# A change to a kernel

A Trainium2 kernel in Tile for eight cores. Each change is traced through the code before it is run; then its result is given, and at the end why.

## The inputs

From the reference program:

~~~python
kernel_name = 'mk_adj_ffn_d1_adj_r2_56a2d4'
~~~

The reference program's inputs, by name, type and shape, before any split over the cores:

~~~text
x: bfloat16 [8, 1024, 128]
adj: bfloat16 [8, 1024, 1024]
nodemask: bfloat16 [8, 1024]
L0_gnn_weight: bfloat16 [5, 128, 128]
L0_gnn_w_ih: bfloat16 [384, 128]
L0_gnn_w_hh: bfloat16 [384, 128]
L0_gnn_b_ih: bfloat16 [384]
L0_gnn_b_hh: bfloat16 [384]
L0_ffn_Wr: bfloat16 [128, 8]
L0_ffn_br: bfloat16 [8]
L0_ffn_W1: bfloat16 [8, 128, 256]
L0_ffn_b1: bfloat16 [8, 256]
L0_ffn_W2: bfloat16 [8, 256, 128]
L0_ffn_b2: bfloat16 [8, 128]
L0_ffn_gamma: bfloat16 [128]
L0_ffn_beta: bfloat16 [128]
~~~

## The kernel

This version passes the check below.

~~~python
import math
from concourse import bass, mybir
from concourse.kernels.custom_comms.operand import get_peer_info
from concourse.libnrt import PhysicalAddress, logical_to_physical_core_id
from concourse.masks import make_identity
ACT = mybir.ActivationFunctionType
ALU = mybir.AluOpType
AX = mybir.AxisListType
ENG = mybir.EngineType
BF = mybir.dt.bfloat16
F32 = mybir.dt.float32
U32 = mybir.dt.uint32
P = 128
N = 1024
NB = 8
NC = 4
CW = 256
E = 8
L = 5
CORES = [list(range(8))]
LN_EPS = 1e-5
EXP_LN_SET = "natural_log_exp_and_others"
ORDER = """
    ag.0A gr.0 r.0 a.31 ag.2V gz.0 z.0 hz.1 ag.1V a.03 gr.1 r.1 gz.1 t.0 zh.0V u.0 hr.2 z.1 t.1 a.23 gr.2
    a.13 zc.0 a.33 u.1 hr.3 nn.0 v.0 hz.2 r.2 zc.1 gz.2 ag.3A nn.1 h.0 z.2 m.0+ t.2 ms.0A+ hz.3 zh.1G v.1
    u.2 gr.3 hr.0+ gz.3 h.1 zh.2G r.3 a.02+ z.3 t.3 m.1+ zc.2 nn.2 ms.1A+ u.3 v.2 a.01+ zc.3 a.00+ nn.3 h.2
    v.3 zh.3G hz.0+ xp+ h.3 xa+ x+ ya+ hr.1+ a.10+ m.2+ ms.2A+ a.12+ a.11+ m.3+ a.20+ a.21+ ms.3A+ a.30+
    a.32+ a.22+
""".split()
FIRST = """
    ag.0A hr.1 cv.3 hr.0 hz.0 gr.0 ag.1A cv.2 gz.0 cv.1 gr.1 f.0 hz.1 r.0 gz.1 t.0 f.1 z.0 f.2 zh.0G f.3
    zc.0 r.1 u.0 t.1 z.1 u.1 zc.1 nn.0 nn.1 zh.1G hr.2 v.0 ag.2A h.0 v.1 h.1 ag.3A hr.3 gr.2 m.0+ hz.3 r.2
    gr.3 hz.2 ms.0V+ t.2 r.3 gz.2 t.3 gz.3 z.2 m.1+ u.2 xp+ z.3 zc.2 a.00+ hr.0+ zh.2G zh.3G ms.1A+ hr.1+
    a.10+ nn.2 a.12+ a.02+ u.3 v.2 nn.3 zc.3 h.2 a.11+ xa+ m.2+ hz.0+ ms.2A+ v.3 a.01+ h.3 x+ m.3+ ya+
    ms.3A+ a.21+ a.20+ a.30+ a.32+ a.22+
""".split()
LAST = """
    ag.0A ag.2V gr.0 a.31 r.0 ag.1V gz.0 z.0 t.0 hz.1 u.0 a.23 gr.1 zc.0 gz.1 a.33 r.1 t.1 zm.0V a.03 zh.0G
    hr.2 z.1 gr.2 nn.0 a.13 zc.1 hz.2 gz.2 r.2 ag.3A hr.3 gr.3 z.2 v.0 zx.0G u.1 t.2 hz.3 zh.1G h.0 zx.1G
    nn.1 gz.3 u.2 zm.1G zc.2 r.3 zh.2V t.3 zm.2G z.3 zc.3 u.3 v.1 zh.3V zx.2G nn.2 zx.3G ce.0 sq.01A sq.00A
    h.1 zm.3V nn.3 v.2 v.3 h.2 tl ce.1 h.3 sq.11V ce.2 sq.21A ce.3 sq.20A sq.10V sq.30V sq.31A
""".split()
def input_shard_spec():
    shard = ("core_a", "core_b", "hbm")
    return {
        "x": (shard, None, None),
        "adj": (shard, None, None),
        "nodemask": (shard, None),
    }
def chip_core(arm, rank):
    logical = arm.logical - arm.logical % 8 + rank
    return PhysicalAddress.from_phys(logical_to_physical_core_id(logical, arm.node_id_4), node_id=arm.node_id_4)
def send(nc, cc, arm, c, every, mine, out_v):
    rank = arm.logical % 8
    if rank:
        to = get_peer_info(arm.pa, chip_core(arm, 0))
        cc.remote_dma(
            every[:, rank, :], mine, remote_sem=cc.sems[c],
            pid=to.peer_pid, routing_id=to.peer_routing_id, dma_engine_mask=to.peer_dma_mask,
        )
        return
    cc.wait_entry_barrier(synchronizes=[every[:]])
    nc.sync.dma_start(out_v[c][:, 0], mine)
    inc = sum(bin(get_peer_info(chip_core(arm, r), arm.pa).peer_dma_mask).count("1") for r in range(1, 8))
    cc.wait_inc(cc.sems[c], inc, acquire=[every[:]])
    nc.sync.dma_start(out_v[c][:, 1:], every[:, 1:])
def kernel(tc, ins, outs):
    nc = tc.nc
    out = outs[0]
    mm = nc.tensor.matmul
    V = nc.vector
    S = nc.scalar
    G = nc.gpsimd
    with (
        tc.sbuf_pool(name="const", bufs=1) as const,
        tc.sbuf_pool(name="work", bufs=2) as work,
        tc.psum_pool(name="psum", bufs=1) as psum,
    ):
        def ps(tag, shape, dt=F32):
            return psum.tile(shape, dt, name="ps" + tag, tag=tag, bufs=2)
        S.preload_act_table_set(EXP_LN_SET)
        load = nc.sync.dma_start
        xs = [const.tile([P, 2, 2, P], BF, name=f"xs{u}") for u in range(2)]
        for u in range(2):
            load(xs[u][:], ins["x"][0].rearrange("(c p b) d -> p c b d", c=NC, b=2)[:, 2 * u : 2 * u + 2])
        pieces = [(b, b + 2, j, j + 1) for j in range(2) for b in range(0, NB, 2)]
        adj = [const.tile([P, hi - lo, (jh - jl) * 512], BF, name=f"adj{lo}{jl}") for lo, hi, jl, jh in pieces]
        amat = [const.tile([P, hi - lo, (jh - jl) * 512], BF, name=f"amat{lo}{jl}") for lo, hi, jl, jh in pieces]
        half = {
            (b, j): amat[i][:, b - lo, (j - jl) * 512 : (j - jl + 1) * 512]
            for i, (lo, hi, jl, jh) in enumerate(pieces) for b in range(lo, hi) for j in range(jl, jh)
        }
        adj_src = ins["adj"][0].rearrange("(b p) j -> p b j", p=P)
        def load_adj(i):
            lo, hi, jl, jh = pieces[i]
            load(adj[i][:], adj_src[:, lo:hi, jl * 512 : jh * 512])
        wg = [const.tile([P, P], BF, name=f"wg{l}") for l in range(L)]
        wih = const.tile([P, 3, P], BF, name="wih")
        whh = const.tile([P, 3, P], BF, name="whh")
        bias_rows = const.tile([6, P], BF, name="bias_rows")
        load(wg[0][:], ins["L0_gnn_weight"][0])
        load_adj(0)
        load(whh[:], ins["L0_gnn_w_hh"].rearrange("(p g) d -> p g d", g=3))
        load_adj(1)
        load(wih[:], ins["L0_gnn_w_ih"].rearrange("(p g) d -> p g d", g=3))
        load_adj(2)
        load_adj(3)
        load(bias_rows[0:3, :], ins["L0_gnn_b_ih"].rearrange("(g c) -> g c", c=P))
        load(bias_rows[3:6, :], ins["L0_gnn_b_hh"].rearrange("(g c) -> g c", c=P))
        for i in range(4, 8):
            load_adj(i)
        for l in range(1, L):
            load(wg[l][:], ins["L0_gnn_weight"][l])
        rows = const.tile([1, 2 * P + E], BF, name="rows")
        load(rows[:, 0:P], ins["L0_ffn_gamma"][:].unsqueeze(0))
        load(rows[:, P : 2 * P], ins["L0_ffn_beta"][:].unsqueeze(0))
        load(rows[:, 2 * P :], ins["L0_ffn_br"][:].unsqueeze(0))
        wr = const.tile([P, E], BF, name="wr")
        load(wr[:], ins["L0_ffn_Wr"][:, :])
        b1r = const.tile([E, 2, P], BF, name="b1r")
        load(b1r[:], ins["L0_ffn_b1"].rearrange("e (g f) -> e g f", f=P))
        b2r = const.tile([E, P], BF, name="b2r")
        load(b2r[:], ins["L0_ffn_b2"][:, :])
        maskT = const.tile([P, N], BF, name="maskT")
        load(maskT[:], ins["nodemask"][:, :].broadcast_to([P, N]))
        w1 = const.tile([P, E, 2 * P], BF, name="w1")
        load(w1[:], ins["L0_ffn_W1"].rearrange("e d f -> d e f"))
        w2 = const.tile([P, E, 2, P], BF, name="w2")
        load(w2[:], ins["L0_ffn_W2"].rearrange("e (g f) d -> f e g d", f=P))
        warm_src = const.tile([P, 512], BF, name="warm_src")
        V.memset(warm_src[:], 0.0)
        ident = const.tile([P, P], BF, name="ident")
        make_identity(nc, ident[:])
        cr = const.tile([P, P + E], BF, name="cr")
        eps = const.tile([P, 1], F32, name="eps")
        V.memset(eps[:], LN_EPS)
        ones_row = const.tile([1, P], BF, name="ones_row")
        V.memset(ones_row[:], 1.0)
        ones = const.tile([P, P], BF, name="ones")
        G.memset(ones[:], 1.0)
        neghalf = const.tile([P, 4], F32, name="neghalf")
        G.memset(neghalf[:], -0.5)
        iota = const.tile([E, 1], F32, name="iota")
        G.iota(iota[:], pattern=[[0, 1]], base=0, channel_multiplier=1, allow_small_or_imprecise_dtypes=True)
        xT = const.tile([P, NC, CW], BF, name="xT")
        hT = [work.tile([P, CW], BF, name=f"hT{c}") for c in range(NC)]
        wihT = const.tile([P, 3, P], BF, name="wihT")
        whhT = const.tile([P, 3, P], BF, name="whhT")
        bias = const.tile([P, 6], F32, name="bias")
        brz = const.tile([P, 2], F32, name="brz")
        b1T = const.tile([P, 2, E], F32, name="b1T")
        gb = const.tile([P, 2 * P], BF, name="gb")
        def warm(n, tag="M"):
            pw = ps(tag, [P, 512])
            for i in range(n):
                mm(pw[:], lhsT=warm_src[:, 0:P], rhs=warm_src[:], start=True, stop=True)
        late = []
        def late_weights():
            pc = ps("M", [P, 2 * E + E + 2 * P])
            for g in range(2):
                mm(pc[:, g * E : (g + 1) * E], lhsT=b1r[:, g, :], rhs=ident[0:E, 0:E], start=True, stop=True)
            mm(pc[:, 2 * E : 3 * E], lhsT=cr[:, 0:P], rhs=wr[:], start=True, stop=True)
            mm(pc[:, 3 * E :], lhsT=ones_row[:], rhs=rows[:, 0 : 2 * P], start=True, stop=True)
            late.append(pc)
        def late_weights_out():
            (pc,) = late
            S.copy(gb[:], pc[:, 3 * E :])
            S.copy(b1T[:].rearrange("p g e -> p (g e)"), pc[:, 0 : 2 * E])
            S.mul(cr[:, P:], pc[:, 2 * E : 3 * E], 1.0 / N)
        x1T = [const.tile([P, CW], BF, name=f"x1T{c}") for c in range(NC)]
        hm = [None] * NC
        mcols = [maskT[:, c * CW : (c + 1) * CW] for c in range(NC)]
        def message(l, c, h):
            pm = ps("M", [P, 2, P])
            for k in range(2):
                mm(pm[:, k, :], lhsT=h[:, k * P : (k + 1) * P], rhs=wg[l][:], start=True, stop=True)
            return pm
        def copy(engine, dst, src):
            if engine == "V":
                V.tensor_copy(dst, src)
            else:
                S.copy(dst, src)
        def message_out(engine, c, pm):
            ms = work.tile([P, 2, P], BF, name=f"ms{c}")
            copy(engine, ms[:], pm[:])
            return ms
        class Aggregate:
            def __init__(self):
                self.bank = [None, None]
                self.left = [16, 16]
            def add(self, q, c, ms, width=1, ks=(0, 1)):
                j = q // 2
                lo = q % 2 * CW
                if self.bank[j] is None:
                    self.bank[j] = ps("A", [P, 512])
                for k in ks:
                    self.left[j] -= width
                    mm(
                        self.bank[j][:, lo : lo + width * CW], lhsT=ms[:, k, :],
                        rhs=half[2 * c + k, j][:, lo : lo + width * CW],
                        start=(self.left[j] == 16 - width), stop=(self.left[j] == 0), skip_group_check=True,
                    )
            def out(self, engine, q):
                a = work.tile([P, CW], BF, name=f"ag{q}")
                copy(engine, a[:], self.bank[q // 2][:, q % 2 * CW : (q % 2 + 1) * CW])
                return a
        def gate_h(bank, g0, g1, h):
            mm(bank[:, 0, :], lhsT=whhT[:, g0, :], rhs=h[:], start=True, stop=False, skip_group_check=True)
            if g1 is not None:
                mm(bank[:, 1, :], lhsT=whhT[:, g1, :], rhs=h[:], start=False, stop=False, skip_group_check=True)
        def gate_i(bank, i, g, ag, stop):
            mm(bank[:, i, :], lhsT=wihT[:, g, :], rhs=ag[:], start=False, stop=stop, skip_group_check=True)
        def sig(name, src, g):
            r = work.tile([P, CW], BF, name=name)
            S.activation(r[:], src, ACT.Sigmoid, bias=brz[:, g : g + 1])
            return r
        def product(engine, name, a, b):
            o = work.tile([P, CW], BF, name=name)
            (V if engine == "V" else G).tensor_tensor(o[:], a, b, op=ALU.mult)
            return o
        def reset_term(c, prn, r):
            t = work.tile([P, CW], BF, name=f"t{c}")
            V.scalar_tensor_tensor(t[:], prn[:, 1, :], bias[:, 5:6], r[:], op0=ALU.add, op1=ALU.mult)
            return t
        def candidate(c, pzi, t):
            t2 = work.tile([P, CW], BF, name=f"t2{c}")
            V.tensor_tensor(t2[:], pzi[:, 1, :], t[:], op=ALU.add)
            return t2
        def tanh(c, t2):
            nn = work.tile([P, CW], BF, name=f"nn{c}")
            S.activation(nn[:], t2[:], ACT.Tanh, bias=bias[:, 2:3])
            return nn
        def complement(c, z):
            zc = work.tile([P, CW], BF, name=f"zc{c}")
            V.tensor_scalar(zc[:], z[:], -1.0, 1.0, op0=ALU.mult, op1=ALU.add)
            return zc
        w2c = const.tile([P, E, 2, P], BF, name="w2c")
        b2c = const.tile([E, P], BF, name="b2c")
        groups = [(0, 3), (3, 6), (6, 8)]
        means = []
        def experts_mean(l):
            lo, hi = groups[l]
            nm = const.tile([P, 2 * (hi - lo)], F32, name=f"nm{l}")
            V.tensor_reduce(nm[:], w2[:, lo:hi].rearrange("f e g d -> f (e g) d"), axis=AX.X, op=ALU.add)
            V.tensor_scalar(nm[:], nm[:], 1.0 / P, None, op0=ALU.mult)
            means.append(nm)
        def experts_centre(l):
            lo, hi = groups[l]
            G.tensor_tensor(
                w2c[:, lo:hi].rearrange("f e g d -> f (e g) d"),
                w2[:, lo:hi].rearrange("f e g d -> f (e g) d"),
                means[l][:].unsqueeze(2).broadcast_to([P, 2 * (hi - lo), P]), op=ALU.subtract,
            )
        def b2_centre():
            nb = work.tile([E, 1], F32, name="nb")
            V.tensor_reduce(nb[:], b2r[:], axis=AX.X, op=ALU.add)
            V.tensor_scalar(nb[:], nb[:], -1.0 / P, None, op0=ALU.mult)
            V.tensor_scalar(b2c[:], b2r[:], nb[:], None, op0=ALU.add)
        xcn = [const.tile([P, 2, P], BF, name=f"xcn{c}") for c in range(NC)]
        lgt = const.tile([P, NC, 2, E], F32, name="lgt")
        mvx = const.tile([P, NC, 2, 2], F32, name="mvx")
        rstd = const.tile([P, NC, 2], F32, name="rstd")
        x1v = [t[:].rearrange("d (p b) -> d b p", b=2) for t in x1T]
        pxn = [None] * NC
        def ln2_center(c):
            pxn[c] = ps("M" if c < 2 else "A", [P, 2, P + E])
            for b in range(2):
                mm(pxn[c][:, b, :], lhsT=x1v[c][:, b, :], rhs=cr[:], start=True, stop=True)
        pending = []
        def ln2_square(c, blocks, on_dve):
            for b in blocks:
                if on_dve:
                    st = const.tile([P, 6], F32, name=f"stx{c}{b}")
                    V.bn_stats(st[:], pxn[c][:, b, 0:P])
                    pending.append((mvx[:, c, b, :], st))
                else:
                    junk = work.tile([P, P], BF, name="junk")
                    S.activation(
                        junk[:], pxn[c][:, b, 0:P], ACT.Square, scale=P**-0.5, accum_out=mvx[:, c, b, 1:2]
                    )
        def ln2_logit(c):
            V.tensor_copy(lgt[:, c], pxn[c][:, :, P:])
        def ln2_out(c):
            S.copy(xcn[c][:], pxn[c][:, :, 0:P])
        ordered = tc.manual_schedule(engines={ENG.PE, ENG.Activation, ENG.DVE, ENG.Pool})
        ordered.__enter__()
        def convert(i):
            V.tensor_scalar(amat[i][:], adj[i][:], 0.0, None, op0=ALU.not_equal)
        def token_slots(t):
            return t.rearrange("d (p b) -> d b p", b=2)
        def transposed(src, tag):
            px = ps(tag, [P, 2, CW])
            for i in range(2):
                for b in range(2):
                    mm(token_slots(px[:, i, :])[:, b, :], lhsT=src[:, i, b, :], rhs=ident[:], start=True, stop=True)
            return px
        def gate_weights(src):
            pt = ps("RZ", [P, 3 * P])
            for g in range(3):
                mm(
                    pt[:].rearrange("d (p g) -> d g p", g=3)[:, g, :], lhsT=src[:, g, :], rhs=ident[:],
                    start=True, stop=True,
                )
            return pt
        stx = [const.tile([P, 2, 2, 6], F32, name=f"st0{u}") for u in range(2)]
        mv0 = [const.tile([P, 2, 2, 2], F32, name=f"mv0{u}") for u in range(2)]
        rs0 = [const.tile([P, 2, 2], F32, name=f"rs0{u}") for u in range(2)]
        dg0 = [const.tile([P, 2, 2, P], BF, name=f"dg0{u}") for u in range(2)]
        nm0 = [const.tile([P, 2, 2, 2], BF, name=f"nmean0{u}") for u in range(2)]
        blocks = [(i, b) for i in range(2) for b in range(2)]
        def x_stats(u):
            for i, b in blocks:
                V.bn_stats(stx[u][:, i, b, :], xs[u][:, i, b, :])
        def x_aggr(u):
            for i, b in blocks:
                V.bn_aggr(mv0[u][:, i, b, :], stx[u][:, i, b, :])
            ln0 = work.tile([P, 2, 2], F32, name="ln0")
            S.activation(ln0[:], mv0[u][:, :, :, 1], ACT.Ln, bias=eps[:])
            S.activation(rs0[u][:], ln0[:], ACT.Exp, scale=-0.5)
        def x_scale(u):
            for i, b in blocks:
                V.tensor_scalar(dg0[u][:, i, b, :], ident[:], rs0[u][:, i, b : b + 1], None, op0=ALU.mult)
        def x_mean(u):
            mean = mv0[u][:, :, :, 0]
            V.tensor_scalar(nm0[u][:, 0], mean, -1.0, None, op0=ALU.mult)
            V.scalar_tensor_tensor(nm0[u][:, 1], mean, -1.0, nm0[u][:, 0], op0=ALU.mult, op1=ALU.subtract)
        def x_normal(u):
            px = ps("IH", [P, 2, CW])
            for i, b in blocks:
                terms = [nm0[u][:, k, i, b : b + 1].broadcast_to([P, P]) for k in range(2)] + [xs[u][:, i, b, :]]
                for n, term in enumerate(terms):
                    mm(
                        token_slots(px[:, i, :])[:, b, :], lhsT=term, rhs=dg0[u][:, i, b, :],
                        start=(n == 0), stop=(n == 2), skip_group_check=True,
                    )
            return px
        warm(10)
        h = {0: hT}
        ms = {0: [None] * NC}
        aggs = {0: Aggregate()}
        bank_rn = {}
        bank_zi = {}
        def gates_h(l, c):
            bank_rn[l, c] = ps("RZ", [P, 2, CW])
            gate_h(bank_rn[l, c], 0, 2, h[l][c])
        def gates_hz(l, c):
            bank_zi[l, c] = ps("IH", [P, 2, CW])
            gate_h(bank_zi[l, c], 1, None, h[l][c])
        def first_aggregate(j, c, ks=(0, 1)):
            aggs[0].add(2 * j, c, ms[0][c], 2, ks)
        x_stats(0)
        x_aggr(0)
        x_mean(0)
        x_stats(1)
        x_aggr(1)
        x_scale(0)
        x_mean(1)
        convert(0)
        x_scale(1)
        px = x_normal(0)
        for i in range(2):
            S.copy(hT[i][:], px[:, i, :])
        pt = [gate_weights(whh)]
        for c in range(2):
            ms[0][c] = message_out("A", c, message(0, c, hT[c]))
        px = x_normal(1)
        pt.append(gate_weights(wih))
        V.tensor_copy(hT[2][:], px[:, 0, :])
        S.copy(hT[3][:], px[:, 1, :])
        first_aggregate(0, 0)
        S.copy(whhT[:].rearrange("d g c -> d (g c)"), pt[0][:])
        convert(1)
        for c in range(2, 4):
            ms[0][c] = message_out("A", c, message(0, c, hT[c]))
        first_aggregate(0, 1)
        pb = ps("M", [P, 6])
        mm(pb[:], lhsT=bias_rows[:], rhs=ident[0:6, 0:6], start=True, stop=True)
        S.preload_act_table(ACT.Sigmoid)
        for c in range(2, 4):
            convert(c)
            first_aggregate(0, c)
        V.tensor_copy(bias[:], pb[:])
        V.tensor_tensor(brz[:], bias[:, 0:2], bias[:, 3:5], op=ALU.add)
        V.tensor_copy(wihT[:].rearrange("d g c -> d (g c)"), pt[1][:])
        convert(4)
        V.tensor_scalar(cr[:, 0:P], ident[:], -1.0 / P, None, op0=ALU.add)
        def masked(c):
            hm[c] = product("G", f"hm{c}", h[L - 1][c][:], mcols[c])
        def step(l, kind, c, q, engine):
            last = l == L - 1
            if kind == "tl":
                S.preload_act_table_set(EXP_LN_SET)
            elif kind == "ce":
                ln2_center(c)
            elif kind == "sq":
                ln2_square(c, (q,), engine == "V")
            elif kind == "m":
                value["m", l, c] = message(l, c, h[l][c])
            elif kind == "ms":
                ms.setdefault(l, [None] * NC)[c] = message_out(engine, c, value["m", l, c])
            elif kind == "a":
                aggs.setdefault(l, Aggregate()).add(q, c, ms[l][c])
            elif kind == "f":
                first_aggregate(1, c)
            elif kind == "cv":
                convert(4 + c)
            elif kind == "hr":
                gates_h(l, c)
            elif kind == "hz":
                gates_hz(l, c)
            elif kind == "ag":
                value["ag", c] = aggs[l].out(engine, c)
            elif kind == "gr":
                gate_i(bank_rn[l, c], 0, 0, value["ag", c], True)
            elif kind == "gz":
                gate_i(bank_zi[l, c], 0, 1, value["ag", c], False)
                gate_i(bank_zi[l, c], 1, 2, value["ag", c], True)
            elif kind == "r":
                value["r", c] = sig(f"r{c}", bank_rn[l, c][:, 0, :], 0)
            elif kind == "z":
                value["z", c] = sig(f"z{c}", bank_zi[l, c][:, 0, :], 1)
            elif kind == "zh":
                value["zh", c] = product(engine, f"zh{c}", value["z", c][:], (hm if last else h[l])[c][:])
                if l == L - 2 and c == 3:
                    masked(0)
                    masked(1)
            elif kind == "zx":
                zx = work.tile([P, CW], BF, name=f"zx{c}")
                (V if engine == "V" else G).tensor_tensor(zx[:], value["zh", c][:], xT[:, c, :], op=ALU.add)
                value["zh", c] = zx
            elif kind == "zm":
                value["zc", c] = product(engine, f"zcm{c}", value["zc", c][:], mcols[c])
            elif kind == "t":
                value["t", c] = reset_term(c, bank_rn[l, c], value["r", c])
            elif kind == "u":
                value["u", c] = candidate(c, bank_zi[l, c], value["t", c])
            elif kind == "nn":
                value["nn", c] = tanh(c, value["u", c])
            elif kind == "zc":
                value["zc", c] = complement(c, value["z", c])
            elif kind == "v":
                value["v", c] = product("V", f"v{c}", value["zc", c][:], value["nn", c][:])
            elif kind == "h":
                dst = x1T[c] if last else work.tile([P, CW], BF, name=f"hT{c}")
                V.tensor_tensor(dst[:], value["v", c][:], value["zh", c][:], op=ALU.add)
                h.setdefault(l + 1, [None] * NC)[c] = dst
                if l == L - 2 and c == 3:
                    masked(2)
                    masked(3)
            elif kind == "x":
                if last:
                    b2_centre()
                else:
                    experts_mean(l - 1)
            elif kind == "ya":
                if not last:
                    experts_centre(l - 1)
            elif kind == "xp":
                if l == 1:
                    late_weights()
                elif l < 4:
                    value["xp"] = transposed(xs[l - 2], "M")
            elif kind == "xa":
                if l == 1:
                    late_weights_out()
                elif l < 4:
                    S.copy(xT[:, 2 * l - 4 : 2 * l - 2, :], value["xp"][:])
        value = {}
        queue = []
        def parse(word):
            kind, _, place = word.rstrip("+-").partition(".")
            engine = place[-1] if place[-1:] in ("A", "V", "G") else None
            c, q = ([int(d) for d in place.rstrip("AVG")] + [0, 0])[:2]
            return kind, c, q, engine
        for word in FIRST:
            step(word.count("+"), *parse(word))
        for i, word in enumerate(ORDER):
            ahead = word.count("+") - word.count("-")
            kind, c, q, engine = parse(word)
            for l in range(1, L):
                at = (l - ahead, i)
                if (1, 0) <= at < (L - 1, 0):
                    queue.append((at, l, kind, c, q, engine))
        queue.sort(key=lambda item: item[0])
        for _, *item in queue:
            step(*item)
        for word in LAST:
            step(L - 1, *parse(word))
        for dst, st in pending:
            V.bn_aggr(dst, st[:])
        x1b = [const.tile([P, 4, P], BF, name=f"x1b{q}") for q in range(2)]
        px1 = []
        for q in range(2):
            px = ps("IH", [P, 4, P], BF)
            for i in range(2):
                for b in range(2):
                    nc.tensor.transpose(px[:, 2 * i + b, :], x1v[2 * q + i][:, b, :], ident[:])
            px1.append(px)
        def x1_natural(q):
            V.tensor_tensor(x1b[q][:], px1[q][:], gb[:, P:].unsqueeze(1).broadcast_to([P, 4, P]), op=ALU.add)
        lnv = work.tile([P, NC * 2], F32, name="lnv")
        S.activation(lnv[:], mvx[:, :, :, 1].rearrange("p c b -> p (c b)"), ACT.Ln, bias=eps[:])
        S.activation(rstd[:].rearrange("p c b -> p (c b)"), lnv[:], ACT.Exp, scale=-0.5)
        for c in range(NC):
            ln2_logit(c)
        x1_natural(0)
        prod = work.tile([P, NC * 2, E], BF, name="prod")
        V.tensor_tensor(
            prod[:], lgt[:].rearrange("p c b e -> p (c b) e"),
            rstd[:].rearrange("p c b -> p (c b)").unsqueeze(2).broadcast_to([P, NC * 2, E]), op=ALU.mult,
        )
        warm(2, "RZ")
        pl = ps("RZ", [P, E])
        mm(pl[:], lhsT=ones_row[:], rhs=rows[:, 2 * P :], start=True, stop=False)
        for i in range(2 * NC):
            mm(pl[:], lhsT=ones[:], rhs=prod[:, i, :], start=False, stop=(i == 2 * NC - 1))
        dg = [const.tile([P, 2, P], BF, name=f"dg{c}") for c in range(NC)]
        xn2T = [const.tile([P, 2, CW], BF, name=f"xn2T{q}") for q in range(2)]
        def diagonal(c):
            eng = G if c == 3 else V
            for b in range(2):
                eng.tensor_scalar(dg[c][:, b, :], ident[:], rstd[:, c, b : b + 1], None, op0=ALU.mult)
        def normal(q):
            pn = ps("RZ", [P, 2, CW])
            for i in range(2):
                for b in range(2):
                    c = 2 * q + i
                    mm(
                        pn[:, i, b * P : (b + 1) * P], lhsT=xcn[c][:, b, :], rhs=dg[c][:, b, :],
                        start=True, stop=True,
                    )
            S.copy(xn2T[q][:], pn[:])
        for c in range(NC):
            ln2_out(c)
        diagonal(3)
        x1_natural(1)
        diagonal(0)
        nmx = work.tile([P, 1], F32, name="nmx")
        V.tensor_reduce(nmx[:], pl[:], axis=AX.X, op=ALU.max, negate=True)
        ex = work.tile([P, E], F32, name="ex")
        sm = work.tile([P, 1], F32, name="sm")
        S.activation(ex[:], pl[:], ACT.Exp, bias=nmx[:], accum_out=sm[:])
        S.preload_act_table(ACT.Gelu)
        ri = work.tile([P, 1], F32, name="ri")
        V.reciprocal(ri[:], sm[:])
        rw = work.tile([P, E], F32, name="rw")
        V.tensor_scalar(rw[:], ex[:], ri[:], None, op0=ALU.mult)
        rwall = work.tile([P, 8, E], F32, name="rwall")
        with tc.collective(replica_groups=CORES, shared_outs=[rwall[:]], sems=1) as cc:
            inc = cc.remote_dma_broadcast_einops(rwall[:], rw[:], remote_sem=cc.sems[0], repeat="R p f -> S p R f")
            cc.wait_inc(cc.sems[0], inc, acquire=[rwall[:]])
        cap = float(math.ceil(8 * N * 1.25 / E)) / N
        rwc = work.tile([P, E], F32, name="rwc")
        diagonal(1)
        V.tensor_scalar(rwc[:], rw[:], cap, None, op0=ALU.mult)
        diagonal(2)
        warm(4)
        normal(0)
        normal(1)
        warm(2)
        every = [const.tile([P, 8, CW], BF, name=f"every{c}") for c in range(NC)]
        sends = tc.collective(replica_groups=CORES, shared_outs=[t[:] for t in every], sems=NC)
        cs = sends.__enter__()
        tot = work.tile([P, E], F32, name="tot")
        V.tensor_reduce(tot[:], rwall[:].rearrange("p r e -> p e r"), axis=AX.X, op=ALU.add)
        sc = work.tile([P, E], F32, name="sc")
        V.reciprocal(sc[:], tot[:])
        ss = work.tile([P, E], F32, name="ss")
        V.scalar_tensor_tensor(ss[:], sc[:], 1.0 / cap, rwc[:], op0=ALU.min, op1=ALU.mult)
        top = work.tile([P, 8], F32, name="top")
        V.max(top[:], ss[:])
        idx = work.tile([P, 8], U32, name="idx")
        V.max_index(idx[:], top[:], ss[:])
        sh = work.tile([P, E], F32, name="sh")
        V.tensor_scalar(sh[:], top[:], top[:, 0:1], None, op0=ALU.subtract)
        th = work.tile([P, E], F32, name="th")
        S.activation(th[:], sh[:], ACT.Tanh, scale=0.5)
        def expert(engine, k):
            return nc.values_load(
                idx[0:1, k : k + 1], engines=[engine], min_val=0, max_val=E - 1,
                skip_runtime_bounds_check_because="max_index of a row of 8 values is within 0..7",
            )
        e_pe = [expert(ENG.PE, 0), None]
        e_ac = [expert(ENG.Activation, k) for k in range(2)]
        e_dv = [expert(ENG.DVE, 0), None]
        dn = work.tile([P, E], F32, name="dn")
        V.tensor_scalar(dn[:], th[:], -1.0, 1.0, op0=ALU.mult, op1=ALU.add)
        idf = work.tile([E, 2], F32, name="idf")
        V.tensor_copy(idf[:], idx[0:E, 0:2])
        V.reciprocal(dn[:], dn[:])
        hot = work.tile([E, 2], F32, name="hot")
        V.tensor_tensor(hot[:], idf[:], iota[:].broadcast_to([E, 2]), op=ALU.is_equal)
        ex2 = work.tile([P, E], F32, name="ex2")
        sm2 = work.tile([P, 1], F32, name="sm2")
        V.scalar_tensor_tensor(ex2[:], th[:], 1.0, dn[:], op0=ALU.add, op1=ALU.mult, accum_out=sm2[:])
        ri2 = work.tile([P, 1], F32, name="ri2")
        V.reciprocal(ri2[:], sm2[:])
        df = work.tile([P, 1], F32, name="df")
        V.tensor_scalar(df[:], ex2[:, 0:1], ex2[:, 1:2], ri2[:], op0=ALU.subtract, op1=ALU.mult)
        e_dv[1] = expert(ENG.DVE, 1)
        mix = work.tile([E, 2], F32, name="mix")
        V.tensor_scalar(mix[:, 0:1], hot[:, 0:1], hot[:, 1:2], 0.5, op0=ALU.subtract, op1=ALU.mult)
        V.tensor_scalar(mix[:, 1:2], hot[:, 0:1], hot[:, 1:2], 0.5, op0=ALU.add, op1=ALU.mult)
        hid = [const.tile([P, 4, 512], BF, name=f"hid{q}") for q in range(2)]
        pf = [[], []]
        def first(q, n):
            k, f = n // 2, n % 2
            if e_pe[k] is None:
                e_pe[k] = expert(ENG.PE, k)
            p1 = ps((("RZ", "IH"), ("A", "M"))[q][f] if (q, n) != (1, 3) else "RZ", [P, 512])
            mm(
                p1[:],
                lhsT=w1[:, bass.ds(e_pe[k], 1), f * P : (f + 1) * P].rearrange("p o f -> p (o f)"),
                rhs=xn2T[q][:].rearrange("p i q -> p (i q)"), start=True, stop=True,
            )
            pf[q].append(p1)
        for n in range(4):
            first(0, n)
        for n in range(3):
            first(1, n)
        def gelu(c, n):
            q, lo = c // 2, (c % 2) * CW
            k, f = n // 2, n % 2
            S.activation(
                hid[q][:, n, lo : lo + CW], pf[q][n][:, lo : lo + CW], ACT.Gelu,
                bias=b1T[:, f, bass.ds(e_ac[k], 1)],
            )
        t2w = work.tile([P, 1], F32, name="t2w")
        for n in range(2):
            gelu(0, n)
        S.activation(t2w[:], df[:], ACT.Tanh, scale=0.5)
        for n in range(2, 4):
            gelu(0, n)
        for n in range(4):
            gelu(1, n)
        tw = work.tile([P, 2], F32, name="tw")
        V.tensor_scalar(tw[:, 0:1], t2w[:], 0.5, 0.5, op0=ALU.mult, op1=ALU.add)
        V.tensor_scalar(tw[:, 1:2], t2w[:], -0.5, 0.5, op0=ALU.mult, op1=ALU.add)
        wcol = work.tile([E, 1], BF, name="wcol")
        V.tensor_scalar(wcol[:], mix[:, 0:1], t2w[0:E, :], mix[:, 1:2], op0=ALU.mult, op1=ALU.add)
        w2s = []
        for k in range(2):
            wk = work.tile([P, 2, P], BF, name=f"w2s{k}")
            V.tensor_scalar(
                wk[:].unsqueeze(1), w2c[:, bass.ds(e_dv[k], 1), :, :], tw[:, k : k + 1], None, op0=ALU.mult
            )
            w2s.append(wk)
        py = [None] * NC
        def second(c):
            q, lo = c // 2, (c % 2) * CW
            py[c] = ps(("M", "IH", "RZ", "IH")[c], [P, 2, P])
            for b in range(2):
                mm(
                    py[c][:, b, :], lhsT=dg[c][:, b, :], rhs=xcn[c][:, b, :],
                    start=(b == 0), stop=False, skip_group_check=True,
                )
            for b in range(2):
                mm(
                    py[c][:, b, :], lhsT=wcol[:].broadcast_to([E, P]), rhs=b2c[:],
                    start=False, stop=False, skip_group_check=True,
                )
            for n in range(4):
                for b in range(2):
                    mm(
                        py[c][:, b, :], lhsT=hid[q][:, n, lo + b * P : lo + (b + 1) * P],
                        rhs=w2s[n // 2][:, n % 2, :], start=False, stop=(n == 3), skip_group_check=True,
                    )
        out_v = out.rearrange("r (c p b) d -> c p r (b d)", c=NC, b=2)
        r3 = [None] * NC
        def ln3(c, o):
            if o is not None:
                yn = work.tile([P, 2, P], BF, name="yn")
                for b in range(2):
                    V.scalar_tensor_tensor(
                        yn[:, b, :], py[o][:, b, :], r3[o][:, b : b + 1], gb[:, 0:P], op0=ALU.mult, op1=ALU.mult
                    )
            if c is not None:
                st = work.tile([P, 2, 6], F32, name="st")
                mv = work.tile([P, 2, 2], F32, name="mv")
                V.bn_stats(st[:, 0, :], py[c][:, 0, :])
            if o is not None:
                fin = work.tile([P, 2, P], BF, name=f"fin{o}")
                V.tensor_tensor(fin[:], yn[:], x1b[o // 2][:, o % 2 * 2 : o % 2 * 2 + 2, :], op=ALU.add)
            if c is not None:
                V.bn_stats(st[:, 1, :], py[c][:, 1, :])
                for b in range(2):
                    V.bn_aggr(mv[:, b, :], st[:, b, :])
                r3[c] = work.tile([P, 2], F32, name="r3")
                ve = work.tile([P, 2], F32, name="ve")
                V.tensor_scalar(ve[:], mv[:, :, 1], LN_EPS, None, op0=ALU.add)
            if o is not None:
                flat = fin[:].rearrange("p b d -> p (b d)")
                for arm in tc.SwitchCoreId([ENG.Pool, ENG.SP]):
                    send(nc, cs, arm, o, every[o], flat, out_v)
            if c is not None:
                G.tensor_tensor(r3[c][:], ve[:], neghalf[:, 0:2], op=ALU.pow)
        second(0)
        ln3(0, None)
        first(1, 3)
        for n in range(4):
            gelu(2, n)
        second(1)
        ln3(1, None)
        for n in range(4):
            gelu(3, n)
        second(2)
        ln3(2, 0)
        second(3)
        ln3(3, 1)
        ln3(None, 2)
        ln3(None, 3)
        sends.__exit__(None, None, None)
        ordered.__exit__(None, None, None)
~~~

## The check

Each version is built for the chip and then run in the instruction-level simulator with its race detector on. The run must end, and the outputs must be finite and agree with the reference within bounds. A version can fail by a data race, a semaphore race, a deadlock, NaN or inf, wrong values, a read of memory that it has not written, or a refusal by the build. The simulator fills memory that was never written with NaN and refuses most reads of bytes that still belong to an earlier tile. Tile gives a tile its slot at its first write; tiles of one tag take their slots in the order in which the code first writes them, while other ready work may be reordered; a deadlock over slots is found when the kernel is built.

## Change 1, to the kernel above

~~~diff
--- before.py
+++ after.py
@@ -304,33 +304,40 @@
             return pt
         stx = [const.tile([P, 2, 2, 6], F32, name=f"st0{u}") for u in range(2)]
         mv0 = [const.tile([P, 2, 2, 2], F32, name=f"mv0{u}") for u in range(2)]
-        rs0 = [const.tile([P, 2, 2], F32, name=f"rs0{u}") for u in range(2)]
+        rs0 = [const.tile([P, 2, 2], BF, name=f"rs0{u}") for u in range(2)]
         dg0 = [const.tile([P, 2, 2, P], BF, name=f"dg0{u}") for u in range(2)]
         nm0 = [const.tile([P, 2, 2, 2], BF, name=f"nmean0{u}") for u in range(2)]
         blocks = [(i, b) for i in range(2) for b in range(2)]
-        def x_stats(u):
+        def x_stats(u, blocks=blocks):
             for i, b in blocks:
                 V.bn_stats(stx[u][:, i, b, :], xs[u][:, i, b, :])
         def x_aggr(u):
             for i, b in blocks:
                 V.bn_aggr(mv0[u][:, i, b, :], stx[u][:, i, b, :])
+        def x_rstd(u, between=lambda: None):
             ln0 = work.tile([P, 2, 2], F32, name="ln0")
             S.activation(ln0[:], mv0[u][:, :, :, 1], ACT.Ln, bias=eps[:])
+            between()
             S.activation(rs0[u][:], ln0[:], ACT.Exp, scale=-0.5)
         def x_scale(u):
-            for i, b in blocks:
-                V.tensor_scalar(dg0[u][:, i, b, :], ident[:], rs0[u][:, i, b : b + 1], None, op0=ALU.mult)
-        def x_mean(u):
+            V.tensor_tensor(
+                dg0[u][:].rearrange("p i b q -> p (i b) q"), ident[:].unsqueeze(1).broadcast_to([P, 4, P]),
+                rs0[u][:].rearrange("p i b -> p (i b)").unsqueeze(2).broadcast_to([P, 4, P]), op=ALU.mult,
+            )
+        def x_mean(u, k):
             mean = mv0[u][:, :, :, 0]
-            V.tensor_scalar(nm0[u][:, 0], mean, -1.0, None, op0=ALU.mult)
-            V.scalar_tensor_tensor(nm0[u][:, 1], mean, -1.0, nm0[u][:, 0], op0=ALU.mult, op1=ALU.subtract)
-        def x_normal(u):
-            px = ps("IH", [P, 2, CW])
-            for i, b in blocks:
+            if k == 0:
+                V.tensor_scalar(nm0[u][:, 0], mean, -1.0, None, op0=ALU.mult)
+            else:
+                V.scalar_tensor_tensor(nm0[u][:, 1], mean, -1.0, nm0[u][:, 0], op0=ALU.mult, op1=ALU.subtract)
+        def x_normal(c, tag):
+            u, i = c // 2, c % 2
+            px = ps(tag, [P, CW])
+            for b in range(2):
                 terms = [nm0[u][:, k, i, b : b + 1].broadcast_to([P, P]) for k in range(2)] + [xs[u][:, i, b, :]]
                 for n, term in enumerate(terms):
                     mm(
-                        token_slots(px[:, i, :])[:, b, :], lhsT=term, rhs=dg0[u][:, i, b, :],
+                        token_slots(px[:])[:, b, :], lhsT=term, rhs=dg0[u][:, i, b, :],
                         start=(n == 0), stop=(n == 2), skip_group_check=True,
                     )
             return px
@@ -350,29 +357,35 @@
             aggs[0].add(2 * j, c, ms[0][c], 2, ks)
         x_stats(0)
         x_aggr(0)
-        x_mean(0)
-        x_stats(1)
+        x_rstd(0)
+        x_stats(1, blocks[:1])
+        x_mean(0, 0)
+        x_stats(1, blocks[1:2])
+        x_mean(0, 1)
+        x_stats(1, blocks[2:3])
+        x_scale(0)
+        x_stats(1, blocks[3:])
         x_aggr(1)
-        x_scale(0)
-        x_mean(1)
+        x_mean(1, 0)
         convert(0)
+        x_mean(1, 1)
+        px = [x_normal(c, "IH") for c in range(2)]
+        x_rstd(1, lambda: S.copy(hT[0][:], px[0][:]))
         x_scale(1)
-        px = x_normal(0)
-        for i in range(2):
-            S.copy(hT[i][:], px[:, i, :])
+        S.copy(hT[1][:], px[1][:])
         pt = [gate_weights(whh)]
         for c in range(2):
             ms[0][c] = message_out("A", c, message(0, c, hT[c]))
-        px = x_normal(1)
+        px += [x_normal(2, "A"), x_normal(3, "IH")]
+        first_aggregate(0, 0)
         pt.append(gate_weights(wih))
-        V.tensor_copy(hT[2][:], px[:, 0, :])
-        S.copy(hT[3][:], px[:, 1, :])
-        first_aggregate(0, 0)
+        V.tensor_copy(hT[2][:], px[2][:])
+        S.copy(hT[3][:], px[3][:])
+        convert(1)
+        first_aggregate(0, 1)
         S.copy(whhT[:].rearrange("d g c -> d (g c)"), pt[0][:])
-        convert(1)
         for c in range(2, 4):
             ms[0][c] = message_out("A", c, message(0, c, hT[c]))
-        first_aggregate(0, 1)
         pb = ps("M", [P, 6])
         mm(pb[:], lhsT=bias_rows[:], rhs=ident[0:6, 0:6], start=True, stop=True)
         S.preload_act_table(ACT.Sigmoid)
~~~

### Trace

1. Diff order.
 - `rs0` goes from F32 to BF, shape [P, 2, 2].
 - `x_stats` gains a `blocks` argument with a default.
 - `x_aggr` loses its Ln/Exp tail; a new `x_rstd(u, between)` holds it, with `ln0` from `work`.
 - `x_scale` turns four `tensor_scalar` calls into one `tensor_tensor` on [P, 4, P].
 - `x_mean` is split by `k`.
 - `x_normal(c, tag)` makes one [P, CW] PSUM tile per chunk instead of [P, 2, CW] per pair.
 - The prologue is reordered. Chunks 0, 1 and 3 use tag `IH` and chunk 2 uses tag `A`. `first_aggregate(0, 0)`, `first_aggregate(0, 1)` and `convert(1)` move.

2. Does a bf16 `rs0` lose accuracy? Before, the fp32 rstd was multiplied by `ident` (1.0 or 0.0) and written to `dg0`, which is BF. Now `S.activation(rs0[u][:], ...)` rounds to bf16, and 1.0 times that value is exactly representable. The diagonal therefore carries one rounding of the same number in both versions. Off the diagonal, 0 times a finite value is 0. Nothing else in the printed code reads `rs0`. The numbers do not change.

3. Shapes in `x_scale`. `dg0[u][:].rearrange("p i b q -> p (i b) q")` on a contiguous [P, 2, 2, P] gives steps 128 and 1, counts 4 and 128. `ident[:].unsqueeze(1).broadcast_to([P, 4, P])` has steps 0 and 1. `rs0` flattened to [P, 4] and broadcast on the last axis has steps 1 and 0. Row (i, b) column q gets ident[p, q]·rs0[p, i, b], as the loop did. Each operand has a partition dim and two free dims, which fits the three 3-D patterns that the Trainium skill's page on DVE scalar operands gives for the tensor_tensor layout. Both inputs start at partition 0, so its quadrant hazard between two SBUF inputs does not arise.

4. Is every name bound in time? `def x_stats(u, blocks=blocks)` takes its default after `blocks = [(i, b) ...]`, so it is bound. The calls for u=1 use `blocks[:1]`, `[1:2]`, `[2:3]`, `[3:]`: all four entries once, before `x_aggr(1)`. The lambda reads `px[0]` when `between()` runs inside `x_rstd(1, ...)`, and by then `px = [x_normal(c, "IH") for c in range(2)]` has executed. `px += [x_normal(2, "A"), x_normal(3, "IH")]` gives indices 2 and 3, the ones copied to `hT[2]` and `hT[3]`.

5. Are the means written before being read? `x_mean(0, 0)` writes `nm0[0][:, 0]` and `x_mean(0, 1)` reads it to form the remainder −mean − nm0, in that order on DVE. For u=1, `x_mean(1, 0)`, `convert(0)`, `x_mean(1, 1)` keep the same order and follow `x_aggr(1)`. The dependencies within DVE are on named tiles, which Tile tracks and synchronises. Both halves exist before `x_normal(0)`, and for u=1 before `x_normal(2)`.

6. Matmuls of `x_normal`. For c=0: u=0, i=0; c=1: u=0, i=1; c=3: u=1, i=1. This matches the old mapping of `px[:, i, :]` to `hT[2u+i]`. `token_slots(px[:])` gives [P, 2, 128] with element step 2. For b=0, n=0 starts, n=1 and 2 add. Then b=1, n=0 starts and clears the bits of the whole bank. Does that damage b=0? Its group is already complete; the Trainium skill's PSUM page says only bits are cleared, not data, and b=1 writes the other interleaved columns. The b=0 values stand.

7. PSUM slots of `IH`, two buffers: px0 takes one, px1 the other, px3 reuses the slot of px0, then `hz.0` needs px1's and `hz.1` px3's. px0 is freed by the lambda's copy to `hT[0]`, px1 by the copy to `hT[1]`, px3 by `S.copy(hT[3][:], px[3][:])`. All three precede, on Activation, anything that needs the `hz` results. The banks total four tags of two, eight, as before; the smaller tile does not enlarge a tag.

8. Tag `A`: px2 takes slot 0, the j=0 bank of `aggs[0]` takes slot 1 at `first_aggregate(0, 0)`, and the j=1 bank at `f.0` must wait for px2. px2's only reader is `V.tensor_copy(hT[2][:], px[2][:])`, far ahead of `f.0`. The layer-1 bank then waits on a layer-0 bank as before. No held slot lacks a later release.

9. Could the in-order queues close a cycle?
 - Activation runs Ln0, Exp0, Ln1, copy hT0, Exp1, copy hT1, two message copies, copy hT3, copy whhT, two message copies.
 - PE runs x_normal 0 and 1, whh gates, messages 0 and 1, x_normal 2 and 3, aggregate 0, wih gates, aggregate 1, messages 2 and 3.
 - DVE runs the stats and means, `x_scale(0)`, `x_aggr(1)`, `convert(0)`, `x_scale(1)`, copy hT2, `convert(1)`.

 Exp1 waits behind copy hT0, which needs x_normal(0), which needs `x_scale(0)` and Exp0: all earlier. `x_scale(1)` needs Exp1, and x_normal(2) needs `x_scale(1)`. `convert(1)` waits behind copy hT2, which needs x_normal(2), ahead of aggregate 1 on PE. Every edge points backward, so there is no cycle.

10. The remaining tags on that path. `M`: warm, message 0, message 1, message 2, message 3, then `pb`. Message 1 reuses the finished warm slot and message 2 that of message 0, already copied by Activation. `RZ`: two gate tiles; the first is released by the `whhT` copy, the second by the `wihT` copy, both ahead of the layer-0 gates that need those weights anyway.

11. The aggregate's flags. Each `first_aggregate` does two matmuls of width 2, so `left[0]` goes 16→14 (start) →12, then 10, 8, 6, 4, 2, 0 (stop). The c order is still 0, 1, 2, 3. `amat[0]` and `amat[1]` are written by `convert(0)` and `convert(1)`, traced before the matmuls that read them.

12. Activation tables: a copy now sits between Ln1 and Exp1. The Trainium skill's ScalarE page says copy is in every set and that exp and ln share the preloaded set, so no function lacks its entry. `ln0` is made twice in a two-buffer pool. Banks read at the same time (px2 by DVE, px3 by Activation) are in different slots, so they do not collide.

13. Weighing: no fault was found on any schedule. The riskiest new access is px2 in tag `A`, shared with the aggregate banks; `V.tensor_copy(hT[2][:], px[2][:])` closes it before `f.0` asks for the slot. The forecast is that the version passes. The remaining doubt lies in builder checks not visible here.

Verdict before the run: it passes the check (chance of passing: 92 in 100).

### Result

The version passed the check.

## Why change 1 passed

A near version read memory that it had not written, or went out of bounds:

~~~text
concourse.bass_interp.WorkerFailure: Worker process crashed during simulation: 1 (exit code 1), 2 (exit code 1), 3 (exit code 1), 4 (exit code 1), 5 (exit code 1), 6 (exit code 1), 7 (exit code 1), 8 (exit code 1)
Worker 1 raised RuntimeError: Attempt to read data for sbuf tensor rs01_214 (id: 76) accessed memory that's uninitialized
(The other workers' errors are in this exception's `raised`, and on stderr.)
~~~

From that version to this one:

~~~diff
--- before.py
+++ after.py
@@ -370,7 +370,7 @@
         convert(0)
         x_mean(1, 1)
-        x_scale(1)
         px = [x_normal(c, "IH") for c in range(2)]
         x_rstd(1, lambda: S.copy(hT[0][:], px[0][:]))
+        x_scale(1)
         S.copy(hT[1][:], px[1][:])
         pt = [gate_weights(whh)]
@@ -382,7 +382,7 @@
         V.tensor_copy(hT[2][:], px[2][:])
         S.copy(hT[3][:], px[3][:])
+        convert(1)
         first_aggregate(0, 1)
         S.copy(whhT[:].rearrange("d g c -> d (g c)"), pt[0][:])
-        convert(1)
         for c in range(2, 4):
             ms[0][c] = message_out("A", c, message(0, c, hT[c]))
~~~

The place most easily broken is the u=1 rstd chain. The change splits `x_rstd` out of `x_aggr`, so `x_aggr(1)` no longer writes `rs0[1]`.

In this version `x_rstd(1, lambda: S.copy(hT[0][:], px[0][:]))` stands before `x_scale(1)`. Its Exp writes `rs0[1]`, and the new `tensor_tensor` reads it afterwards. `x_scale(0)` likewise follows `x_rstd(0)`.

The near version called `x_scale(1)` before `x_rstd(1, ...)`. Its message, "rs01_214 ... uninitialized", fits the name `f"rs0{u}"` with u=1. The deciding rule, from the code and the message, is that a read traced ahead of the tile's only write finds no writer to wait for. In the kernel before the change, `x_aggr(1)` ended with the Exp, ahead of `x_scale(1)`.

The second moved line guards the same kind of order. `first_aggregate(0, 1)` reads `half[2, 0]` and `half[3, 0]`, both in `amat[1]`, which only `convert(1)` writes. The near version had `convert(1)` after it; the message names only `rs01`, so that failure was not run. The original kernel had `convert(1)` first.

The early matmuls on `dg0[1]`, `x_normal(2, "A")` and `x_normal(3, "IH")`, come after `x_scale(1)`. A simulator pass settles nothing about the chip.

The trace in hindsight. The forecast was right. Step 9 decided it: it put Exp1 ahead of `x_scale(1)`, and `x_scale(1)` ahead of x_normal(2). Step 11 closed the other order, with `convert(1)` traced before the matmuls that read `amat[1]`. The recount agrees: `left[0]` runs 14, 12, 10, 8, 6, 4, 2, 0, and the four tags of two fill eight banks. The pass settles the doubt that step 13 left to the builder's checks. Step 13 ranked px2 in tag `A` as the riskiest access, while the near run shows `rs0[1]` to be the fragile one.

To carry over. When a change splits a producer out of a helper and interleaves the calls, check for each tile, per index, that its writing call comes before its first reading call in the traced order.
